# Clearing the group-norm mean/variance tile before aggregation, with the statistics semaphore's counts renumbered

A Trainium2 kernel in raw Bass, reviewed for correctness before it was run.

## The reference

~~~python
import numpy as np
import jax
import jax.numpy as jnp
def _softmax(x, axis=-1):
    return jax.nn.softmax(x, axis=axis)
def _gelu(x):
    return jax.nn.gelu(x, approximate=True)
def _silu(x):
    return jax.nn.silu(x)
def _sigmoid(x):
    return jax.nn.sigmoid(x)
def _layernorm(x, axis=-1, eps=1e-5):
    m = jnp.mean(x, axis=axis, keepdims=True)
    v = jnp.var(x, axis=axis, keepdims=True)
    return (x - m) / jnp.sqrt(v + eps)
def _scatter_add(tgt, idx, src, axis=0):
    return tgt.at[idx].add(src)
def _segment_sum(src, seg, n):
    return jax.ops.segment_sum(src, seg, n)
kernel_name = 'mk_conv_preact_d1_conv_nchw256_f8da57'
def setup_inputs(seed: int = 0):
    np.random.seed(seed)
    _w = jnp.asarray
    def _rec_inputs():
        import jax
        import jax.numpy as jnp
        _gk = jax.random.key(seed)
        x = 7.22e-05 + 1 * jax.random.normal(jax.random.fold_in(_gk, 1), (8, 256, 64, 64), jnp.float32)
        return x
    x = _rec_inputs()
    def _L0_conv_setup():
        import jax, jax.numpy as jnp
        import numpy as np
        H = 8
        DK = 64
        L = 64
        BN_EPS = 1e-05
        def calc_reindexing_tensor(l, Lr):
            x = jnp.arange(l)[:, None, None]
            i = jnp.arange(l)[None, :, None]
            r = jnp.arange(-(Lr - 1), Lr)[None, None, :]
            return ((i - x == r) & (jnp.abs(i - x) <= Lr)).astype(jnp.float32)
        key = jax.random.key(seed)
        ks = jax.random.split(key, 6)
        b, c, x, y = (8, 256, 64, 64)
        dim_hidden = H * DK
        return {'img': jax.random.normal(ks[0], (b, c, x, y), jnp.float32), 'w_qkv': jax.random.normal(ks[1], (dim_hidden * 3, c), jnp.float32) * 0.02, 'w_out': jax.random.normal(ks[2], (c, dim_hidden), jnp.float32) * 0.02, 'b_out': jnp.zeros((c,), jnp.float32), 'rel_rows': jax.random.normal(ks[3], (2 * L - 1, DK), jnp.float32), 'rel_columns': jax.random.normal(ks[4], (2 * L - 1, DK), jnp.float32), 'bn_gamma': jnp.ones((DK,), jnp.float32), 'bn_beta': jnp.zeros((DK,), jnp.float32)}
    _L0_conv_all = _L0_conv_setup()
    _L0_conv_in = {k: v for k, v in _L0_conv_all.items() if k in ('w_qkv', 'w_out', 'b_out', 'rel_rows', 'rel_columns', 'bn_gamma', 'bn_beta', )}
    del _L0_conv_all
    return {
        "x": x,
        "L0_conv_w_qkv": _L0_conv_in["w_qkv"],
        "L0_conv_w_out": _L0_conv_in["w_out"],
        "L0_conv_b_out": _L0_conv_in["b_out"],
        "L0_conv_rel_rows": _L0_conv_in["rel_rows"],
        "L0_conv_rel_columns": _L0_conv_in["rel_columns"],
        "L0_conv_bn_gamma": _L0_conv_in["bn_gamma"],
        "L0_conv_bn_beta": _L0_conv_in["bn_beta"],
    }
def reference(x, L0_conv_w_qkv, L0_conv_w_out, L0_conv_b_out, L0_conv_rel_rows, L0_conv_rel_columns, L0_conv_bn_gamma, L0_conv_bn_beta):
    import jax
    import jax.numpy as jnp
    def _L0_conv_ref(img, w_qkv, w_out, b_out, rel_rows, rel_columns, bn_gamma, bn_beta):
        import jax, jax.numpy as jnp
        import numpy as np
        H = 8
        DK = 64
        L = 64
        BN_EPS = 1e-05
        def calc_reindexing_tensor(l, Lr):
            x = jnp.arange(l)[:, None, None]
            i = jnp.arange(l)[None, :, None]
            r = jnp.arange(-(Lr - 1), Lr)[None, None, :]
            return ((i - x == r) & (jnp.abs(i - x) <= Lr)).astype(jnp.float32)
        b, c, x, y = img.shape
        m = x * y
        qkv = jnp.einsum('bcxy,oc->boxy', img, w_qkv)
        q, k, v = jnp.split(qkv, 3, axis=1)
        q = q.reshape(b * H, DK, m)
        k = k.reshape(b * H, DK, m)
        v = v.reshape(b * H, DK, m)
        k = jax.nn.softmax(k, axis=-1)
        context = jnp.einsum('ndm,nem->nde', k, v)
        content_out = jnp.einsum('nde,ndm->nem', context, q)
        content_out = content_out.reshape(b * H, DK, x, y)
        q4 = q.reshape(b * H, DK, x, y)
        v4 = v.reshape(b * H, DK, x, y)
        Ix = calc_reindexing_tensor(x, L)
        Px = jnp.einsum('xir,rd->xid', Ix, rel_rows)
        Sx = jnp.einsum('ndxy,xid->nixy', q4, Px)
        Yh = jnp.einsum('nixy,neiy->nexy', Sx, v4)
        mean = Yh.mean(axis=(0, 2, 3), keepdims=True)
        var = Yh.var(axis=(0, 2, 3), keepdims=True)
        Yh = (Yh - mean) * jax.lax.rsqrt(var + BN_EPS)
        Yh = Yh * bn_gamma[None, :, None, None] + bn_beta[None, :, None, None]
        Iy = Ix if x == y else calc_reindexing_tensor(y, L)
        Py = jnp.einsum('yir,rd->yid', Iy, rel_columns)
        Sy = jnp.einsum('ndxy,yid->nixy', q4, Py)
        rel_pos_out = jnp.einsum('nixy,nexi->nexy', Sy, Yh)
        out = content_out + rel_pos_out
        out = out.reshape(b, H * DK, x, y)
        return jnp.einsum('bcxy,oc->boxy', out, w_out) + b_out[None, :, None, None]
    def _gn(v, G=32, eps=1e-5):
        B_, C_, H_, W_ = v.shape
        g = v.reshape(B_, G, C_ // G, H_, W_)
        m = jnp.mean(g, axis=(2, 3, 4), keepdims=True)
        s = jnp.var(g, axis=(2, 3, 4), keepdims=True)
        return ((g - m) / jnp.sqrt(s + eps)).reshape(v.shape)
    def _ln_c(v, eps=1e-6):
        m = jnp.mean(v, axis=1, keepdims=True)
        s = jnp.var(v, axis=1, keepdims=True)
        return (v - m) / jnp.sqrt(s + eps)
    def _ln_t(v, eps=1e-5):
        m = jnp.mean(v, axis=-1, keepdims=True)
        s = jnp.var(v, axis=-1, keepdims=True)
        return (v - m) / jnp.sqrt(s + eps)
    def _to_tokens(v):
        B_, C_, H_, W_ = v.shape
        return v.reshape(B_, C_, H_ * W_).transpose(0, 2, 1)
    def _from_tokens(t, like):
        B_, C_, H_, W_ = like.shape
        return t.transpose(0, 2, 1).reshape(B_, C_, H_, W_)
    x = x + _L0_conv_ref(_gn(x), L0_conv_w_qkv, L0_conv_w_out, L0_conv_b_out, L0_conv_rel_rows, L0_conv_rel_columns, L0_conv_bn_gamma, L0_conv_bn_beta)
    return x
_drawn_inputs = setup_inputs
def setup_inputs(seed=0):
    import zlib
    import numpy as np
    out = dict(_drawn_inputs(seed))
    spreads = {'L0_conv_b_out': (0.0, 0.8), 'L0_conv_bn_gamma': (1.0, 0.2), 'L0_conv_bn_beta': (0.0, 0.1)}
    factors = {}
    for name, (base, spread) in spreads.items():
        noise = np.random.default_rng([zlib.crc32(name.encode()), seed]).standard_normal(out[name].shape)
        drawn = base * np.exp(spread * noise) if base else spread * noise
        out[name] = jnp.asarray(drawn.astype(out[name].dtype))
    for name, factor in factors.items():
        out[name] = (out[name] * factor).astype(out[name].dtype)
    return out
~~~

## The kernel before

This version passed the check below.

Parts that the change does not touch are left out, as marked.

~~~python
from contextlib import ExitStack
import concourse.bass as bass
from concourse import mybir
F32 = mybir.dt.float32
F16 = mybir.dt.float16
ALU = mybir.AluOpType
ACT = mybir.ActivationFunctionType
AX = mybir.AxisListType
P = 128
GN_EPS = 1e-5
BN_EPS = 1e-5
TINY = 1e-30
BANKS = 5
BANK = 512
YST = 2
YSQ = 2
def attention_kernel(nc, x, w_qkv_t, w_out_t, b_out, rel_rows_t, rel_cols_t, gamma, beta,
                     ident_in, group_in, parity_in, out):
    NB, C, H, W = x.shape
    CC = C // P
    DK = rel_rows_t.shape[0]
    HID = w_out_t.shape[0]
    HP = HID // P
    PIX = H * W
    HALF = W // 2
    NT = NB * HP
    NREL = 2 * W - 1
# ... lines 28 to 30 left out
    N_BN = float(NB * (HID // DK) * PIX)
    q_dram = nc.dram_tensor("q_scratch", (NT, 2, DK, 2, 2, H * HALF), F16, kind="Internal").ap()
    y_dram = nc.dram_tensor("y_scratch", (NT, 2, HALF, 2, H, DK), F32, kind="Internal").ap()
    c_dram = nc.dram_tensor("ctx_scratch", (NT, P, DK), F32, kind="Internal").ap()
    TERMS = ((0, 0), (0, 1), (1, 0))
    KV, Q, SX, YH = 2 * 8, 8, 8, 8
# ... lines 37 to 47 left out
    NF = len(fills)
# ... lines 49 to 51 left out
    with ExitStack() as top:
        def sb(name, shape, dt, c=top):
            return c.enter_context(nc.sbuf_tensor(name, list(shape), dt))
        def ps(name, shape, c=top):
            return c.enter_context(nc.psum_tensor(name, list(shape), F32))
        def sem(name, c=top):
            return c.enter_context(nc.semaphore(name))
# ... lines 59 to 78 left out
        with ExitStack() as st, nc.Block() as block:
# ... lines 80 to 101 left out
            @block.gpsimd
            def _(pool):
                pool.wait_ge(s_mx, 4)
                pool.partition_all_reduce(scale_all[:, :], mx[:, :], P, bass.bass_isa.ReduceOp.max).then_inc(s_all, 1)
                pool.memset(minus_half[:, :], -0.5).then_inc(s_all, 1)
            @block.vector
            def _(dve):
# ... lines 109 to 127 left out
                dve.tensor_tensor(factors[:, 2:3], scale_all[:, 0:1], scale_all[:, 2:3], ALU.mult).then_inc(s_sc, 1)
                dve.wait_ge(s_sc, 4)
                dve.tensor_tensor(factors[:, 0:1], scale_all[:, 0:1], inv_all[:, 2:3], ALU.mult).then_inc(s_sc, 1)
                dve.tensor_tensor(factors[:, 1:2], factors[:, 1:2], scale_all[:, 1:2], ALU.mult).then_inc(s_sc, 1)
                dve.tensor_tensor(factors[:, 2:3], factors[:, 2:3], scale_all[:, 3:4], ALU.mult).then_inc(s_sc, 1)
                n = 7
                for src, hi, lo, k in ((w_f, w_hi, w_lo, 0), (rr_f, rr_hi, rr_lo, 1), (rc_f, rc_hi, rc_lo, 2)):
                    s, h, l = (t[:, :, :] if k == 0 else t[:, :] for t in (src, hi, lo))
                    dve.tensor_scalar(s, s, inv_all[:, k:k + 1], None, ALU.mult).then_inc(s_sc, 1)
                    dve.wait_ge(s_sc, n + 1)
                    dve.tensor_copy(h, s).then_inc(s_sc, 1)
                    dve.wait_ge(s_sc, n + 2)
                    dve.tensor_tensor(l, s, h, ALU.subtract).then_inc(s_sc, 1)
                    n += 3
                dve.wait_ge(s_sc, n)
        with p1, nc.Block() as block:
            x_f = sb("x_f", [P, CC, PIX], F32, p1)
            x_hi = sb("x_hi", [P, CC, PIX], F16, p1)
            x_lo = sb("x_lo", [P, CC, PIX], F16, p1)
            k_f = sb("k_f", [P, HALF, P], F32, p1)
            p_hi = sb("p_hi", [P, HALF, P], F16, p1)
            p_lo = sb("p_lo", [P, HALF, P], F16, p1)
            VW = P + 2
            v_hi = sb("v_hi", [P, 2, HALF, VW], F16, p1)
            v_lo = sb("v_lo", [P, 2, HALF, VW], F16, p1)
            q_hi = sb("q_hi", [P, 2, H, HALF], F16, p1)
            q_lo = sb("q_lo", [P, 2, H, HALF], F16, p1)
            sx_hi = sb("sx_hi", [P, 2 * HALF, 2, H], F16, p1)
            sx_lo = sb("sx_lo", [P, 2 * HALF, 2, H], F16, p1)
            yst = sb("yst", [P, YST, BANK], F32, p1)
            ysq = sb("ysq", [P, YSQ, BANK], F32, p1)
            kmax_halves = sb("kmax_halves", [P, 2, P], F32, p1)
            kmax = sb("kmax", [P, P], F32, p1)
            diag = sb("diag", [P, P], F32, p1)
            negmax = sb("negmax", [P, P], F32, p1)
            colmax = sb("colmax", [P, 1], F32, p1)
            cden = sb("cden", [P, 1], F32, p1)
            cst = sb("cst", [P, DK], F32, p1)
            bn6 = sb("bn6", [P, CC, 8, 6], F32, p1)
            mv = sb("mv", [P, CC, 2], F32, p1)
            gs = sb("gs", [P, CC, 2], F32, p1)
            rstd = sb("rstd", [P, CC], F32, p1)
            nbias = sb("nbias", [P, CC], F32, p1)
            filled = sem("filled", p1)
            hi_done = sem("hi_done", p1)
            freed = sem("freed", p1)
            x_in = sem("x_in", p1)
            bn_done = sem("bn_done", p1)
            gn_sum = sem("gn_sum", p1)
            gn_root = sem("gn_root", p1)
            x_norm = sem("x_norm", p1)
            x_hi_done = sem("x_hi_done", p1)
            x_lo_a = sem("x_lo_a", p1)
            x_lo_b = sem("x_lo_b", p1)
            kmax_done = sem("kmax_done", p1)
            small = sem("small", p1)
            max_done = sem("max_done", p1)
            shifted = sem("shifted", p1)
            exp_done = sem("exp_done", p1)
            p_hi_done = sem("p_hi_done", p1)
            p_lo_done = sem("p_lo_done", p1)
            ctx_done = sem("ctx_done", p1)
            ctx_out = sem("ctx_out", p1)
            ctx_st = sem("ctx_st", p1)
            q_st = sem("q_st", p1)
            y_st = [sem(f"y_st{s}", p1) for s in range(YST)]
            sums = sem("sums", p1)
            init = sem("init", p1)
            NXC = 4
            XC = PIX // NXC
            NBN = 16 + 2 + 2 + 1 + 4 + 2
            def evacuated(b, key):
                return b * NF + (BANKS + 1 + pos[key])
            xh_kv = [t[:, :, :].rearrange("p c (k y) -> p c y k", y=HALF) for t in (x_hi, x_lo)]
            xh_q = [t[:, :, :].rearrange("p c (x g y) -> p c g x y", g=2, y=HALF) for t in (x_hi, x_lo)]
            w_kv = [t[:, :, HID:3 * HID].rearrange("p c (t n) -> p c t n", t=2) for t in (w_hi, w_lo)]
            @block.sync
            def _(sp):
                def load_x(index, nth):
                    sp.wait_ge(x_lo_a, nth * NXC)
                    sp.wait_ge(x_lo_b, nth * NXC)
                    for c in range(CC):
                        sp.dma_start(x_f[:, c, :], x_chunks[index, c]).then_inc(x_in, 16)
                load_x(0, 0)
                with sp.Fori(0, NB) as b:
                    load_x((b + 1) % NB, b + 1)
                    for hp in range(HP):
                        t = b * HP + hp
                        sp.wait_ge(freed, evacuated(b, ("q", hp, Q - 1)))
                        for part, src in enumerate((q_hi, q_lo)):
                            for g in range(2):
                                sp.dma_start(q_dram[t].rearrange("h d l g n -> l g d h n")[part, g],
                                             src[g * 64:g * 64 + 64, :, :, :].rearrange("p h x y -> p h (x y)")
                                             ).then_inc(q_st, 16)
                        for i in range(YH):
                            sp.wait_ge(freed, evacuated(b, ("yh", hp, i)))
                            for g in range(2):
                                sp.dma_start(
                                    y_dram[t, g, 4 * i:4 * i + 4].rearrange("y h x e -> x (y h) e"),
                                    yst[g * 64:g * 64 + 64, i % YST, :].rearrange("p (y e) -> p y e", e=DK)
                                    ).then_inc(y_st[i % YST], 16)
                        sp.wait_ge(ctx_out, t * 3 + 3)
                        sp.dma_start(c_dram[t], cst[:, :]).then_inc(ctx_st, 16)
                sp.wait_ge(q_st, 64 * NT)
                sp.wait_ge(ctx_st, 16 * NT)
                for s in range(YST):
                    sp.wait_ge(y_st[s], 32 * NT * YH // YST)
                sp.wait_ge(x_in, 16 * CC * (NB + 1))
            @block.tensor
            def _(pe):
                def pairs(outs, lhs, rhs, first, last, **kw):
                    for n, (a, m) in enumerate(TERMS):
                        mm = pe.matmul(outs, lhs[a], rhs[m], start=first and n == 0,
                                       stop=last and n == 2, **kw)
                    return mm
                def gn_groups(nth):
                    pe.wait_ge(bn_done, nth * NBN + 20)
                    pe.matmul(gn_ps[:, 0:4], group[:, :], mv[:, :, :].rearrange("p c k -> p (c k)"),
                              start=True, stop=True).then_inc(gn_sum, 1)
                gn_groups(0)
                with pe.Fori(0, NB) as b:
                    for n, (kind, hp, i) in enumerate(fills):
                        t = b * HP + hp
                        r = n % BANKS
                        pe.wait_ge(freed, b * NF + (n + 1))
                        if kind == "kv":
                            if hp == 0 and i == 0:
                                pe.wait_ge(x_lo_a, (b + 1) * NXC)
                                pe.wait_ge(x_lo_b, (b + 1) * NXC)
                            for j in range(2):
                                y2 = 2 * i + j
                                for c in range(CC):
                                    mm = pairs(bank[:, r, j * 256:j * 256 + 256],
                                               [s[:, c, y2] for s in xh_kv],
                                               [s[:, c, :, hp * P:hp * P + P] for s in w_kv],
                                               c == 0, c == CC - 1)
                        elif kind == "q":
                            x0, h2 = (i // 2) * 16, i % 2
                            for c in range(CC):
                                for k, (a, m) in enumerate(TERMS):
                                    for g in range(2):
                                        ww = (w_hi, w_lo)[a][:, c, hp * P + h2 * 64:hp * P + h2 * 64 + 64]
                                        mm = pe.matmul(bank[g * 64:g * 64 + 64, r, :], ww,
                                                       xh_q[m][:, c, g, x0:x0 + 16, :],
                                                       start=(c == 0 and k == 0), stop=(c == CC - 1 and k == 2))
                        elif kind == "sx":
                            if i % 2 == 0:
                                pe.wait_ge(freed, evacuated(b, ("q", hp, i + 1)))
                            for j in range(8):
                                xx = 8 * i + j
                                mm = pairs(bank[:, r, j * 64:j * 64 + 64],
                                           [s[:, 2 * (H - 1 - xx):2 * (H - 1 - xx) + P] for s in (rr_hi, rr_lo)],
                                           [s[:, :, xx, :] for s in (q_hi, q_lo)], True, True)
                        else:
                            if i == 0:
                                pe.wait_ge(freed, evacuated(b, ("sx", hp, SX - 1)))
                            for j in range(4):
                                y2 = 4 * i + j
                                for h2 in range(2):
                                    mm = pairs(bank[:, r, (2 * j + h2) * 64:(2 * j + h2) * 64 + 64],
                                               [s[:, h2 * HALF + y2, :, :].rearrange("p g x -> p (g x)") for s in (sx_hi, sx_lo)],
                                               [s[:, hp % 2, y2, h2 * 64:h2 * 64 + 64] for s in (v_hi, v_lo)],
                                               True, True)
                        mm.then_inc(filled, 1)
                        for h in range(HP):
                            if n == after_kv[h] + 2:
                                pe.wait_ge(kmax_done, (b * HP + h) * 3 + 3)
                                pe.transpose(small_ps[:, 0:P], kmax[:, :], ident[:, :]).then_inc(small, 1)
                            if n == after_kv[h] + 5:
                                pe.wait_ge(max_done, (b * HP + h) * 3 + 2)
                                pe.matmul(small_ps[:, P:2 * P], ones[:, :], diag[:, :],
                                          start=True, stop=True).then_inc(small, 1)
                        if (kind, i) == ("yh", YH - 1):
                            pe.wait_ge(p_lo_done, t * 4 + 4)
                            pe.wait_ge(ctx_out, t * 3)
                            for y2 in range(HALF):
                                for k, (a, m) in enumerate(TERMS):
                                    mm = pe.matmul(ctx_ps[:, 0:VW], (p_hi, p_lo)[a][:, y2, :],
                                                   (v_hi, v_lo)[m][:, hp % 2, y2, :],
                                                   start=(y2 == 0 and k == 0), stop=(y2 == HALF - 1 and k == 2))
                            mm.then_inc(ctx_done, 1)
                        if (kind, hp, i) == ("q", 2, 5):
                            gn_groups(b + 1)
            @block.scalar
            def _(act):
                def split_x(nth, c, piece):
                    act.wait_ge(x_norm, nth * 8 + c * NXC + piece + 1)
                    s = slice(piece * XC, piece * XC + XC)
                    act.activation(x_hi[:, c, s], x_f[:, c, s], ACT.Copy).then_inc(x_hi_done, 1)
# ... lines 317 to 319 left out
                with act.Fori(0, NB) as b:
                    for n, (kind, hp, i) in enumerate(fills):
                        t = b * HP + hp
                        src = bank[:, n % BANKS, :]
                        if kind == "kv" and i == 0:
                            act.wait_ge(p_lo_done, t * 4)
                        if kind == "q" and i == 0:
                            act.wait_ge(q_st, t * 64)
                        if kind == "yh":
                            act.wait_ge(sums, (t * YH + i) * 2 + 4)
                        act.wait_ge(filled, b * NF + (n + 1))
                        if kind == "kv":
                            v = src.rearrange("p (j t n) -> p j t n", j=2, t=2)
                            act.activation(k_f[:, 2 * i:2 * i + 2, :], v[:, :, 0, :], ACT.Copy)
                            act.activation(v_hi[:, hp % 2, 2 * i:2 * i + 2, 0:P], v[:, :, 1, :],
                                           ACT.Copy).then_inc(hi_done, 1)
                        elif kind == "q":
                            x0, h2 = (i // 2) * 16, i % 2
                            act.activation(q_hi[:, h2, x0:x0 + 16, :].rearrange("p x y -> p (x y)"), src,
                                           ACT.Copy).then_inc(hi_done, 1)
                        elif kind == "sx":
                            for g in range(2):
                                o = act.activation(sx_hi[:, :, g, 8 * i:8 * i + 8],
                                                   src.rearrange("p (x h) -> p h x", x=8),
                                                   ACT.Copy, scale=parity[:, g:g + 1])
                            o.then_inc(hi_done, 1)
                        else:
                            act.activation(ysq[:, i % YSQ, :], src, ACT.Square).then_inc(hi_done, 1)
                        for h in range(HP):
                            j = n - after_kv[h] - 8
                            if 0 <= j < 4:
                                c = (b * HP + h) * 4 + (j + 1)
                                act.wait_ge(shifted, c)
                                kk = k_f[:, 8 * j:8 * j + 8, :]
                                act.activation(kk, kk, ACT.Exp, scale=scale_all[:, 0:1]).then_inc(exp_done, 1)
                            j = n - after_kv[h] - 10
                            if 0 <= j < 4:
                                c = (b * HP + h) * 4 + (j + 1)
                                act.wait_ge(exp_done, c)
                                act.wait_ge(ctx_done, b * HP + h)
                                act.activation(p_hi[:, 8 * j:8 * j + 8, :], k_f[:, 8 * j:8 * j + 8, :],
                                               ACT.Copy).then_inc(p_hi_done, 1)
                        if kind in ("sx", "yh") and hp == HP - 1:
                            m = n - pos["sx", HP - 1, 0]
                            if m < 8:
                                split_x(b + 1, m // NXC, m % NXC)
            def context_out(dve, t):
                dve.wait_ge(ctx_done, t + 1)
                dve.wait_ge(ctx_st, t * 16)
                dve.reciprocal(cden[:, :], ctx_ps[:, P:P + 1]).then_inc(ctx_out, 1)
                dve.wait_ge(ctx_out, t * 3 + 1)
                for g in range(2):
                    s = slice(g * 64, g * 64 + 64)
                    dve.tensor_scalar(cst[s, :], ctx_ps[s, g * 64:g * 64 + 64], cden[s, 0:1], factors[s, 0:1],
                                      ALU.mult, ALU.mult).then_inc(ctx_out, 1)
            @block.vector
            def _(dve):
                dve.memset(v_hi[:, 0, :, P:VW], 1.0).then_inc(init, 1)
                dve.memset(v_hi[:, 1, :, P:VW], 1.0).then_inc(init, 1)
                dve.memset(v_lo[:, 0, :, P:VW], 0.0).then_inc(init, 1)
                dve.memset(v_lo[:, 1, :, P:VW], 0.0).then_inc(init, 1)
                dve.memset(colmax[:, :], 0.0).then_inc(freed, BANKS)
                def gn_stats(nth, k):
                    c, j = k // 8, k % 8
                    if k % 8 == 0:
                        dve.wait_ge(x_in, nth * 16 * CC + 16 * CC)
                    dve.bn_stats(bn6[:, c, j, :], x_f[:, c, j * 512:j * 512 + 512]).then_inc(bn_done, 1)
                def gn_channels(nth):
                    base = nth * NBN
                    dve.wait_ge(bn_done, base + 16)
                    for c in range(CC):
                        dve.bn_aggr(mv[:, c, :], bn6[:, c, :, :].rearrange("p a b -> p (a b)")).then_inc(bn_done, 1)
                    dve.wait_ge(bn_done, base + 18)
                    for c in range(CC):
                        dve.scalar_tensor_tensor(mv[:, c, 1:2], mv[:, c, 0:1], mv[:, c, 0:1], mv[:, c, 1:2],
                                                 ALU.mult, ALU.add).then_inc(bn_done, 1)
                def gn_scale(nth):
                    base = nth * NBN + 20
                    dve.wait_ge(gn_sum, nth + 1)
                    dve.tensor_copy(gs[:, :, :].rearrange("p c k -> p (c k)"), gn_ps[:, 0:4]).then_inc(bn_done, 1)
                    dve.wait_ge(bn_done, base + 1)
                    dve.tensor_tensor(rstd[:, :], gs[:, :, 0], gs[:, :, 0], ALU.mult).then_inc(bn_done, 1)
                    dve.wait_ge(bn_done, base + 2)
                    dve.tensor_tensor(rstd[:, :], gs[:, :, 1], rstd[:, :], ALU.subtract).then_inc(bn_done, 1)
                    dve.wait_ge(bn_done, base + 3)
                    dve.tensor_scalar(rstd[:, :], rstd[:, :], 0.0, None, ALU.max).then_inc(bn_done, 1)
                    dve.wait_ge(bn_done, base + 4)
                    dve.tensor_scalar(rstd[:, :], rstd[:, :], GN_EPS, None, ALU.add).then_inc(bn_done, 1)
                def gn_bias(nth):
                    base = nth * NBN + 20
                    dve.wait_ge(gn_root, nth + 1)
                    dve.tensor_tensor(nbias[:, :], gs[:, :, 0], rstd[:, :], ALU.mult).then_inc(bn_done, 1)
                    dve.wait_ge(bn_done, base + 6)
                    dve.tensor_scalar(nbias[:, :], nbias[:, :], -1.0, None, ALU.mult).then_inc(bn_done, 1)
                def gn_apply(nth, k):
                    c, j = k // NXC, k % NXC
                    if k == 0:
                        dve.wait_ge(bn_done, nth * NBN + NBN)
                    s = x_f[:, c, j * XC:j * XC + XC]
                    dve.tensor_scalar(s, s, rstd[:, c:c + 1], nbias[:, c:c + 1],
                                      ALU.mult, ALU.add).then_inc(x_norm, 1)
                def split_x(nth, j):
                    dve.wait_ge(x_hi_done, nth * 8 + (j + 1))
                    s = slice(j * XC, j * XC + XC)
                    dve.tensor_tensor(x_lo[:, 0, s], x_f[:, 0, s], x_hi[:, 0, s], ALU.subtract).then_inc(x_lo_a, 1)
                for k in range(16):
                    gn_stats(0, k)
                gn_channels(0)
                gn_scale(0)
                gn_bias(0)
                for k in range(8):
                    gn_apply(0, k)
                for j in range(NXC):
                    split_x(0, j)
                with dve.Fori(0, NB) as b:
                    for n, (kind, hp, i) in enumerate(fills):
                        t = b * HP + hp
                        src = bank[:, n % BANKS, :]
                        if kind == "yh":
                            dve.wait_ge(y_st[i % YST], (t * (YH // YST) + i // YST) * 32)
                            dve.wait_ge(sums, (t * YH + i) * 2 + 4)
                        dve.wait_ge(hi_done, b * NF + (n + 1))
                        if kind == "kv":
                            v = src.rearrange("p (j t n) -> p j t n", j=2, t=2)
                            dve.tensor_tensor(v_lo[:, hp % 2, 2 * i:2 * i + 2, 0:P], v[:, :, 1, :],
                                              v_hi[:, hp % 2, 2 * i:2 * i + 2, 0:P], ALU.subtract).then_inc(freed, 1)
                            if i % 8 == 7:
                                j = i // 8
                                dve.tensor_reduce(kmax_halves[:, j, :],
                                                  k_f[:, 16 * j:16 * j + 16, :].rearrange("p y c -> p c y"),
                                                  AX.X, ALU.max).then_inc(kmax_done, 1)
                            if i == KV - 1:
                                dve.wait_ge(kmax_done, t * 3 + 2)
                                dve.tensor_reduce(kmax[:, :], kmax_halves[:, :, :].rearrange("p y c -> p c y"),
                                                  AX.X, ALU.max).then_inc(kmax_done, 1)
                            if hp == 2:
                                gn_stats(b + 1, i)
                            if hp == 3 and i < 8:
                                gn_apply(b + 1, i)
                        elif kind == "q":
                            x0, h2 = (i // 2) * 16, i % 2
                            dve.tensor_tensor(q_lo[:, h2, x0:x0 + 16, :].rearrange("p x y -> p (x y)"), src,
                                              q_hi[:, h2, x0:x0 + 16, :].rearrange("p x y -> p (x y)"),
                                              ALU.subtract).then_inc(freed, 1)
                            if (hp, i) == (2, 3):
                                gn_channels(b + 1)
                            if (hp, i) == (2, 7):
                                gn_scale(b + 1)
                        elif kind == "sx":
                            if (hp, i) == (2, 4):
                                gn_bias(b + 1)
                            for g in range(2):
                                s = slice(8 * i, 8 * i + 8)
                                o = dve.scalar_tensor_tensor(sx_lo[:, :, g, s],
                                                             src.rearrange("p (x h) -> p h x", x=8),
                                                             parity[:, g:g + 1], sx_hi[:, :, g, s],
                                                             ALU.mult, ALU.subtract)
                            o.then_inc(freed, 1)
                        else:
                            dve.tensor_copy(yst[:, i % YST, :], src).then_inc(freed, 1)
                        for h in range(HP):
                            th = b * HP + h
                            if n == after_kv[h] + 3:
                                dve.wait_ge(small, th * 2 + 1)
                                dve.tensor_reduce(colmax[:, :], small_ps[:, 0:P], AX.X, ALU.max,
                                                  negate=True).then_inc(max_done, 1)
                                dve.wait_ge(max_done, th * 3 + 1)
                                dve.tensor_scalar(diag[:, :], ident[:, :], colmax[:, 0:1], None,
                                                  ALU.mult).then_inc(max_done, 1)
                            if n == after_kv[h] + 6:
                                dve.wait_ge(small, th * 2 + 2)
                                dve.tensor_copy(negmax[:, :], small_ps[:, P:2 * P]).then_inc(max_done, 1)
                            j = n - after_kv[h] - 11
                            if 0 <= j < 4:
                                dve.wait_ge(p_hi_done, th * 4 + (j + 1))
                                s = slice(8 * j, 8 * j + 8)
                                dve.tensor_tensor(p_lo[:, s, :], k_f[:, s, :], p_hi[:, s, :],
                                                  ALU.subtract).then_inc(p_lo_done, 1)
                        if (kind, i) == ("q", 4) and hp > 0:
                            context_out(dve, b * HP + (hp - 1))
                        if (kind, hp) in (("sx", HP - 1), ("yh", HP - 1)):
                            m = n - pos["sx", HP - 1, 0] - 1
                            if 0 <= m < NXC:
                                split_x(b + 1, m)
                    context_out(dve, b * HP + (HP - 1))
            @block.gpsimd
            def _(pool):
                def split_x(nth, j):
                    pool.wait_ge(x_hi_done, nth * 8 + (NXC + j + 1))
                    s = slice(j * XC, j * XC + XC)
                    pool.tensor_tensor(x_lo[:, 1, s], x_f[:, 1, s], x_hi[:, 1, s], ALU.subtract).then_inc(x_lo_b, 1)
                def gn_power(nth):
                    pool.wait_ge(bn_done, nth * NBN + 25)
                    pool.tensor_tensor(rstd[:, :], rstd[:, :], minus_half[:, 0:CC], ALU.pow).then_inc(gn_root, 1)
                def shift(t, j):
                    if j == 0:
                        pool.wait_ge(max_done, t * 3 + 3)
                    kk = k_f[:, 8 * j:8 * j + 8, :]
                    pool.tensor_tensor(kk, kk, negmax[:, :].unsqueeze(1).to_broadcast([P, 8, P]),
                                       ALU.add).then_inc(shifted, 1)
                def take_sums(b, hp, i):
                    u = (b * HP + hp) * YH + i
                    pool.wait_ge(freed, evacuated(b, ("yh", hp, i)))
                    pool.wait_ge(sums, u * 2 + 5)
                    pool.tensor_tensor(acc[:, 0, :], acc[:, 0, :], yst[:, i % YST, :], ALU.add).then_inc(sums, 1)
                    pool.wait_ge(sums, u * 2 + 6)
                    pool.tensor_tensor(acc[:, 1, :], acc[:, 1, :], ysq[:, i % YSQ, :], ALU.add).then_inc(sums, 1)
                pool.memset(acc[:, :, :], 0.0).then_inc(sums, 6)
                gn_power(0)
                for j in range(NXC):
                    split_x(0, j)
                with pool.Fori(0, NB) as b:
                    for hp in range(HP):
                        if hp > 0:
                            for i in range(YH - 2):
                                take_sums(b, hp - 1, i)
                        for j in range(4):
                            shift(b * HP + hp, j)
                        if hp > 0:
                            for i in range(YH - 2, YH):
                                take_sums(b, hp - 1, i)
                        if hp == 2:
                            gn_power(b + 1)
                    for j in range(NXC):
                        split_x(b + 1, j)
                    for i in range(YH):
                        take_sums(b, HP - 1, i)
        SY, RO, PR = 8, 8, CC * 8
        fills2 = [("sy", 0, i) for i in range(SY)]
        for hp in range(HP):
            for i in range(RO):
                if hp + 1 < HP:
                    fills2.append(("sy", hp + 1, i))
                fills2.append(("ro", hp, i))
        fills2 += [("pr", 0, i) for i in range(PR)]
        NF2 = len(fills2)
        assert NF2 % BANKS == 0
        pos2 = {f: n for n, f in enumerate(fills2)}
        YC = 4
        XY = H // YC
        XS = 4
        with ExitStack() as p2, nc.Block() as block:
            q2 = sb("q2", [P, 2, 2, 2, H, HALF], F16, p2)
            y_f = sb("y_f", [P, YC, XY, DK], F32, p2)
            yb_hi = sb("yb_hi", [P, H, 2, DK], F16, p2)
            yb_lo = sb("yb_lo", [P, H, 2, DK], F16, p2)
            sy_hi = sb("sy_hi", [P, 2, H, W], F16, p2)
            sy_lo = sb("sy_lo", [P, 2, H, W], F16, p2)
            o_hi = sb("o_hi", [P, HP, PIX], F16, p2)
            o_lo = sb("o_lo", [P, HP, PIX], F16, p2)
            wo_f = sb("wo_f2", [P, HP, C], F32, p2)
            wo_hi = sb("wo_hi", [P, HP, C], F16, p2)
            wo_lo = sb("wo_lo", [P, HP, C], F16, p2)
            c_f = sb("c_f", [P, DK], F32, p2)
            cb_hi = sb("cb_hi", [P, 2, 2, DK], F16, p2)
            cb_lo = sb("cb_lo", [P, 2, 2, DK], F16, p2)
            x_res = sb("x_res", [P, XS, BANK], F32, p2)
            bias = sb("bias", [P, CC], F32, p2)
            gam = sb("gam", [P, DK], F32, p2)
            bet = sb("bet", [P, DK], F32, p2)
            st = sb("st", [P, 2, DK], F32, p2)
            mean = sb("mean", [P, DK], F32, p2)
            var = sb("var", [P, DK], F32, p2)
# ... lines 583 to 602 left out
            NSTAT = 12
# ... lines 604 to 803 left out
            @block.gpsimd
            def _(pool):
                pool.wait_ge(stat, 7)
                pool.tensor_tensor(var[:, :], var[:, :], minus_half[:, :], ALU.pow).then_inc(root, 1)
                pool.wait_ge(stat, 11)
                with pool.Fori(0, NT) as t:
                    for c in range(YC):
                        yy = y_f[:, c, :, :]
                        pool.wait_ge(y_in[c], t * 16 + 16)
                        pool.tensor_tensor(yy, yy, y_mul[:, :].unsqueeze(1).to_broadcast([P, XY, DK]),
                                           ALU.mult).then_inc(y_norm, 1)
                        pool.wait_ge(y_norm, t * (2 * YC) + (2 * c + 1))
                        pool.tensor_tensor(yy, yy, y_add[:, :].unsqueeze(1).to_broadcast([P, XY, DK]),
                                           ALU.add).then_inc(y_norm, 1)
def kernel(x, L0_conv_w_qkv, L0_conv_w_out, L0_conv_b_out, L0_conv_rel_rows, L0_conv_rel_columns,
# ... lines 819 to 836 left out
    args = [nc.dram_tensor(n, a.shape, mybir.dt.from_np(a.dtype), kind="ExternalInput").ap()
            for n, a in arrays.items()]
    out = nc.dram_tensor("out", arrays["x"].shape, F32, kind="ExternalOutput").ap()
# ... lines 840 to 843 left out
~~~

## The change

The group-norm path now sets both channel-chunk rows of `mv` to zero before `bn_aggr` fills them, so each image's aggregation starts from a known state. The two memsets join the existing `bn_done` sequence on the vector engine, which grows from 27 to 29 increments per image. The later thresholds in `gn_groups`, `gn_scale`, `gn_bias` and `gn_power` move up by two, and `gn_apply` follows through `NBN`.

~~~diff
--- before.py
+++ after.py
@@ -194,9 +194,9 @@
             sums = sem("sums", p1)
             init = sem("init", p1)
             NXC = 4
             XC = PIX // NXC
-            NBN = 16 + 2 + 2 + 1 + 4 + 2
+            NBN = 16 + 2 + 2 + 2 + 1 + 4 + 2
             def evacuated(b, key):
                 return b * NF + (BANKS + 1 + pos[key])
             xh_kv = [t[:, :, :].rearrange("p c (k y) -> p c y k", y=HALF) for t in (x_hi, x_lo)]
             xh_q = [t[:, :, :].rearrange("p c (x g y) -> p c g x y", g=2, y=HALF) for t in (x_hi, x_lo)]
@@ -240,9 +240,9 @@
                         mm = pe.matmul(outs, lhs[a], rhs[m], start=first and n == 0,
                                        stop=last and n == 2, **kw)
                     return mm
                 def gn_groups(nth):
-                    pe.wait_ge(bn_done, nth * NBN + 20)
+                    pe.wait_ge(bn_done, nth * NBN + 22)
                     pe.matmul(gn_ps[:, 0:4], group[:, :], mv[:, :, :].rearrange("p c k -> p (c k)"),
                               start=True, stop=True).then_inc(gn_sum, 1)
                 gn_groups(0)
                 with pe.Fori(0, NB) as b:
@@ -386,16 +386,19 @@
                     dve.bn_stats(bn6[:, c, j, :], x_f[:, c, j * 512:j * 512 + 512]).then_inc(bn_done, 1)
                 def gn_channels(nth):
                     base = nth * NBN
                     dve.wait_ge(bn_done, base + 16)
+                    dve.memset(mv[:, 0, :], 0.0).then_inc(bn_done, 1)
+                    dve.wait_ge(bn_done, base + 17)
+                    dve.memset(mv[:, 1, :], 0.0).then_inc(bn_done, 1)
                     for c in range(CC):
                         dve.bn_aggr(mv[:, c, :], bn6[:, c, :, :].rearrange("p a b -> p (a b)")).then_inc(bn_done, 1)
-                    dve.wait_ge(bn_done, base + 18)
+                    dve.wait_ge(bn_done, base + 20)
                     for c in range(CC):
                         dve.scalar_tensor_tensor(mv[:, c, 1:2], mv[:, c, 0:1], mv[:, c, 0:1], mv[:, c, 1:2],
                                                  ALU.mult, ALU.add).then_inc(bn_done, 1)
                 def gn_scale(nth):
-                    base = nth * NBN + 20
+                    base = nth * NBN + 22
                     dve.wait_ge(gn_sum, nth + 1)
                     dve.tensor_copy(gs[:, :, :].rearrange("p c k -> p (c k)"), gn_ps[:, 0:4]).then_inc(bn_done, 1)
                     dve.wait_ge(bn_done, base + 1)
                     dve.tensor_tensor(rstd[:, :], gs[:, :, 0], gs[:, :, 0], ALU.mult).then_inc(bn_done, 1)
@@ -405,9 +408,9 @@
                     dve.tensor_scalar(rstd[:, :], rstd[:, :], 0.0, None, ALU.max).then_inc(bn_done, 1)
                     dve.wait_ge(bn_done, base + 4)
                     dve.tensor_scalar(rstd[:, :], rstd[:, :], GN_EPS, None, ALU.add).then_inc(bn_done, 1)
                 def gn_bias(nth):
-                    base = nth * NBN + 20
+                    base = nth * NBN + 22
                     dve.wait_ge(gn_root, nth + 1)
                     dve.tensor_tensor(nbias[:, :], gs[:, :, 0], rstd[:, :], ALU.mult).then_inc(bn_done, 1)
                     dve.wait_ge(bn_done, base + 6)
                     dve.tensor_scalar(nbias[:, :], nbias[:, :], -1.0, None, ALU.mult).then_inc(bn_done, 1)
@@ -508,9 +511,9 @@
                     pool.wait_ge(x_hi_done, nth * 8 + (NXC + j + 1))
                     s = slice(j * XC, j * XC + XC)
                     pool.tensor_tensor(x_lo[:, 1, s], x_f[:, 1, s], x_hi[:, 1, s], ALU.subtract).then_inc(x_lo_b, 1)
                 def gn_power(nth):
-                    pool.wait_ge(bn_done, nth * NBN + 25)
+                    pool.wait_ge(bn_done, nth * NBN + 27)
                     pool.tensor_tensor(rstd[:, :], rstd[:, :], minus_half[:, 0:CC], ALU.pow).then_inc(gn_root, 1)
                 def shift(t, j):
                     if j == 0:
                         pool.wait_ge(max_done, t * 3 + 3)
~~~

## The check

The check is the build for the chip, then a run in the instruction-level simulator with its race detector on. The run must end, and the outputs must be finite and agree with the reference within bounds. The ways it can end:

A. it passes
B. a data race: two accesses to the same memory (SBUF, PSUM or DRAM) that nothing orders, a PSUM bank conflict among them
C. a semaphore race: a wait that different increments can meet, or an increment or clear that is not ordered with a wait and can change what the wait sees
D. deadlock or hang: instructions wait on each other for ever, whether the build finds the cycle, the simulator stops, or the run times out
E. NaN or inf turns up in an output or on the way
F. wrong values: finite, but they differ from the reference by more than the check allows
G. a read of memory that was never written or still holds another tile's data, or an access out of bounds
H. the build refuses the kernel: no space, an operand or instruction that the hardware rules do not allow, or a check of the builder such as low-precision accumulation
I. the chip stops the program with an error

## The review, before the run

**Semaphore counts.** Per image, `bn_done` now receives 16 from `gn_stats`, 2 from the memsets (18), 2 from `bn_aggr` (20) and 2 from `scalar_tensor_tensor` (22). `gn_scale` adds 5 (27) and `gn_bias` adds 2 (29). `NBN = 16 + 2 + 2 + 2 + 1 + 4 + 2` is 29.

- PE waits for `nth * NBN + 22`, after both variance fixes: correct.
- `gn_scale` uses base 22, so its waits at base+1 to base+4 are 23 to 26: correct.
- `gn_power` waits for 27, after the epsilon add: correct.
- `gn_bias` waits for base+6 = 28, after the first `nbias` write: correct.
- `gn_apply` waits for `nth * NBN + NBN`, after the second: correct.

Only the vector engine increments `bn_done`, in program order. No wait can be met by a foreign increment. The final value is 29·9 = 261, and other semaphores here already go far higher.

**Deadlock.** `gn_channels(b + 1)` still runs at ("q", 2, 3), before PE's `gn_groups(b + 1)` at ("q", 2, 5). `gn_scale` still follows at ("q", 2, 7). The new wait at base+17 is met by the memset just before it. Nothing circular appears.

**`mv` across images.** PE reads `mv` in `gn_groups(nth)`. The next image's memset comes after `dve.wait_ge(gn_sum, nth + 1)` in `gn_scale(nth)`, so the cross-engine reuse is ordered.

**`mv` inside one image.** With base = 0, the vector engine issues:

1. wait 16, then memset `mv[:, 0, :]`, giving 17;
2. wait 17, then memset `mv[:, 1, :]`, giving 18;
3. `bn_aggr` into `mv[:, 0, :]`, giving 19;
4. `bn_aggr` into `mv[:, 1, :]`, giving 20;
5. wait 20, then the two `scalar_tensor_tensor` instructions.

Row 0 is safe: `dve.wait_ge(bn_done, base + 17)` proves its memset complete before its `bn_aggr` issues.

Row 1 is not covered. Its memset is the increment to 18, and nothing waits for 18 before `bn_aggr` writes the same 8 bytes per partition. The next wait is at 20, after both aggregations. The two writes to `mv[:, 1, :]` therefore have only program order between them.

The Trainium skill's VectorE page says that the drain after each vector op does not serve as a data-visibility fence. It also reports that one intervening op removed the stale reads measured on silicon. The row-0 `bn_aggr` stands between the two writes, so real values would probably be right. A detector that builds order from semaphores gives no credit for that.

The rest of the kernel supports the stricter reading. `take_sums` waits for `u * 2 + 6` even with another pool instruction in between. ACT waits on its own `exp_done` with several ACT instructions in between. Outside PE, no visible same-engine overlap is left without a wait. Those cases are mostly read-after-write, so a checker that accepts in-order write-after-write on one engine remains possible.

**Other places.** `bn6` is read after the wait at 16 and rewritten only after later waits. The `rstd`, `gs` and `nbias` chains keep their waits. The memsets write fp32 `[P, 2]` slices in SBUF, which is legal. PSUM use does not change.

**Numerics and initialisation.** `bn_aggr` overwrites both columns of each row, so the zeros do not reach the result in program order. If the row-1 memset did land late, the mean and variance of channels 128 to 255 would be zeroed.

**Least trusted place.** `dve.memset(mv[:, 1, :], 0.0).then_inc(bn_done, 1)` followed by the `c = 1` `bn_aggr` with no wait for base+18. It already occurs in the prologue call `gn_channels(0)`.

Chances: A 0.31, B 0.63, C 0.01, D 0.01, E 0.005, F 0.015, G 0.01, H 0.005, I 0.005.

Forecast: B.

## The result

The version failed with a data race.

~~~text
RaceCondition: Single-core race (core 0)
WRITE(mv) without proper synchronization with prior op WRITE(mv) which is DVE instruction #50, but this WRITE is only synchronized with DVE instructions through #49.
Prior Instruction I-5583 : DVE Memset wait:S[bn_done]>=17 out=[dt.float32@mv_set+2:[[4, 128], [1, 2]]] mode=Const constant=0  update:S[bn_done]++1
Current Instruction I-5585 : DVE BNStatsAggregate out=[dt.float32@mv_set+2:[[4, 128], [1, 2]]] in=[dt.float32@bn6_set+48:[[96, 128], [1, 48]]]  update:S[bn_done]++1
~~~

## The repair

A later version passed the same check. Against the failing version:

~~~diff
--- before.py
+++ after.py
@@ -159,18 +159,19 @@
             kmax_halves = sb("kmax_halves", [P, 2, P], F32, p1)
             kmax = sb("kmax", [P, P], F32, p1)
             diag = sb("diag", [P, P], F32, p1)
             negmax = sb("negmax", [P, P], F32, p1)
             colmax = sb("colmax", [P, 1], F32, p1)
             cden = sb("cden", [P, 1], F32, p1)
             cst = sb("cst", [P, DK], F32, p1)
             bn6 = sb("bn6", [P, CC, 8, 6], F32, p1)
             mv = sb("mv", [P, CC, 2], F32, p1)
+            spare = sb("spare", [P, 2], F32, p1)
             gs = sb("gs", [P, CC, 2], F32, p1)
             rstd = sb("rstd", [P, CC], F32, p1)
             nbias = sb("nbias", [P, CC], F32, p1)
             filled = sem("filled", p1)
             hi_done = sem("hi_done", p1)
             freed = sem("freed", p1)
             x_in = sem("x_in", p1)
             bn_done = sem("bn_done", p1)
             gn_sum = sem("gn_sum", p1)
@@ -189,19 +190,19 @@
             ctx_done = sem("ctx_done", p1)
             ctx_out = sem("ctx_out", p1)
             ctx_st = sem("ctx_st", p1)
             q_st = sem("q_st", p1)
             y_st = [sem(f"y_st{s}", p1) for s in range(YST)]
             sums = sem("sums", p1)
             init = sem("init", p1)
             NXC = 4
             XC = PIX // NXC
-            NBN = 16 + 2 + 2 + 2 + 1 + 4 + 2
+            NBN = 16 + 1 + 2 + 2 + 1 + 4 + 2
             def evacuated(b, key):
                 return b * NF + (BANKS + 1 + pos[key])
             xh_kv = [t[:, :, :].rearrange("p c (k y) -> p c y k", y=HALF) for t in (x_hi, x_lo)]
             xh_q = [t[:, :, :].rearrange("p c (x g y) -> p c g x y", g=2, y=HALF) for t in (x_hi, x_lo)]
             w_kv = [t[:, :, HID:3 * HID].rearrange("p c (t n) -> p c t n", t=2) for t in (w_hi, w_lo)]
             @block.sync
             def _(sp):
                 def load_x(index, nth):
                     sp.wait_ge(x_lo_a, nth * NXC)
@@ -235,19 +236,19 @@
                 sp.wait_ge(x_in, 16 * CC * (NB + 1))
             @block.tensor
             def _(pe):
                 def pairs(outs, lhs, rhs, first, last, **kw):
                     for n, (a, m) in enumerate(TERMS):
                         mm = pe.matmul(outs, lhs[a], rhs[m], start=first and n == 0,
                                        stop=last and n == 2, **kw)
                     return mm
                 def gn_groups(nth):
-                    pe.wait_ge(bn_done, nth * NBN + 22)
+                    pe.wait_ge(bn_done, nth * NBN + 21)
                     pe.matmul(gn_ps[:, 0:4], group[:, :], mv[:, :, :].rearrange("p c k -> p (c k)"),
                               start=True, stop=True).then_inc(gn_sum, 1)
                 gn_groups(0)
                 with pe.Fori(0, NB) as b:
                     for n, (kind, hp, i) in enumerate(fills):
                         t = b * HP + hp
                         r = n % BANKS
                         pe.wait_ge(freed, b * NF + (n + 1))
                         if kind == "kv":
@@ -381,41 +382,39 @@
                 dve.memset(colmax[:, :], 0.0).then_inc(freed, BANKS)
                 def gn_stats(nth, k):
                     c, j = k // 8, k % 8
                     if k % 8 == 0:
                         dve.wait_ge(x_in, nth * 16 * CC + 16 * CC)
                     dve.bn_stats(bn6[:, c, j, :], x_f[:, c, j * 512:j * 512 + 512]).then_inc(bn_done, 1)
                 def gn_channels(nth):
                     base = nth * NBN
                     dve.wait_ge(bn_done, base + 16)
-                    dve.memset(mv[:, 0, :], 0.0).then_inc(bn_done, 1)
-                    dve.wait_ge(bn_done, base + 17)
-                    dve.memset(mv[:, 1, :], 0.0).then_inc(bn_done, 1)
+                    dve.memset(spare[:, 0:2], 0.0).then_inc(bn_done, 1)
                     for c in range(CC):
                         dve.bn_aggr(mv[:, c, :], bn6[:, c, :, :].rearrange("p a b -> p (a b)")).then_inc(bn_done, 1)
-                    dve.wait_ge(bn_done, base + 20)
+                    dve.wait_ge(bn_done, base + 19)
                     for c in range(CC):
                         dve.scalar_tensor_tensor(mv[:, c, 1:2], mv[:, c, 0:1], mv[:, c, 0:1], mv[:, c, 1:2],
                                                  ALU.mult, ALU.add).then_inc(bn_done, 1)
                 def gn_scale(nth):
-                    base = nth * NBN + 22
+                    base = nth * NBN + 21
                     dve.wait_ge(gn_sum, nth + 1)
                     dve.tensor_copy(gs[:, :, :].rearrange("p c k -> p (c k)"), gn_ps[:, 0:4]).then_inc(bn_done, 1)
                     dve.wait_ge(bn_done, base + 1)
                     dve.tensor_tensor(rstd[:, :], gs[:, :, 0], gs[:, :, 0], ALU.mult).then_inc(bn_done, 1)
                     dve.wait_ge(bn_done, base + 2)
                     dve.tensor_tensor(rstd[:, :], gs[:, :, 1], rstd[:, :], ALU.subtract).then_inc(bn_done, 1)
                     dve.wait_ge(bn_done, base + 3)
                     dve.tensor_scalar(rstd[:, :], rstd[:, :], 0.0, None, ALU.max).then_inc(bn_done, 1)
                     dve.wait_ge(bn_done, base + 4)
                     dve.tensor_scalar(rstd[:, :], rstd[:, :], GN_EPS, None, ALU.add).then_inc(bn_done, 1)
                 def gn_bias(nth):
-                    base = nth * NBN + 22
+                    base = nth * NBN + 21
                     dve.wait_ge(gn_root, nth + 1)
                     dve.tensor_tensor(nbias[:, :], gs[:, :, 0], rstd[:, :], ALU.mult).then_inc(bn_done, 1)
                     dve.wait_ge(bn_done, base + 6)
                     dve.tensor_scalar(nbias[:, :], nbias[:, :], -1.0, None, ALU.mult).then_inc(bn_done, 1)
                 def gn_apply(nth, k):
                     c, j = k // NXC, k % NXC
                     if k == 0:
                         dve.wait_ge(bn_done, nth * NBN + NBN)
                     s = x_f[:, c, j * XC:j * XC + XC]
@@ -506,19 +505,19 @@
                                 split_x(b + 1, m)
                     context_out(dve, b * HP + (HP - 1))
             @block.gpsimd
             def _(pool):
                 def split_x(nth, j):
                     pool.wait_ge(x_hi_done, nth * 8 + (NXC + j + 1))
                     s = slice(j * XC, j * XC + XC)
                     pool.tensor_tensor(x_lo[:, 1, s], x_f[:, 1, s], x_hi[:, 1, s], ALU.subtract).then_inc(x_lo_b, 1)
                 def gn_power(nth):
-                    pool.wait_ge(bn_done, nth * NBN + 27)
+                    pool.wait_ge(bn_done, nth * NBN + 26)
                     pool.tensor_tensor(rstd[:, :], rstd[:, :], minus_half[:, 0:CC], ALU.pow).then_inc(gn_root, 1)
                 def shift(t, j):
                     if j == 0:
                         pool.wait_ge(max_done, t * 3 + 3)
                     kk = k_f[:, 8 * j:8 * j + 8, :]
                     pool.tensor_tensor(kk, kk, negmax[:, :].unsqueeze(1).to_broadcast([P, 8, P]),
                                        ALU.add).then_inc(shifted, 1)
                 def take_sums(b, hp, i):
                     u = (b * HP + hp) * YH + i
~~~

## Which parts matter

Each of these was run through the same check:

- the repair without its part at lines 198 to 198 (from `NBN = 16 + 2 + 2 + 2 + 1 + 4 + 2`) of the failing version: deadlocked ("DeadlockException: Deadlock detected! / simulate(): machine quiescent with 29 timeline(s) still parked — deadlock: /   core 0 I-140: parked on SemWait { wait: SyncWait { sync_type: semaphore, id: 114, ant_name: Some("x_lo_a"), wait_mode: sem_ge_reg, wait_value: None, wait_reg: Some("SP_tmp_137") }, receive_overhead_ns: 0 }")
- the repair without its part at lines 244 to 244 (from `pe.wait_ge(bn_done, nth * NBN + 22)`) of the failing version: deadlocked ("DeadlockException: Deadlock detected! / simulate(): machine quiescent with 34 timeline(s) still parked — deadlock: /   core 0 I-140: parked on SemWait { wait: SyncWait { sync_type: semaphore, id: 114, ant_name: Some("x_lo_a"), wait_mode: sem_ge_reg, wait_value: None, wait_reg: Some("SP_tmp_137") }, receive_overhead_ns: 0 }")
- the repair without its part at lines 400 to 400 (from `base = nth * NBN + 22`) of the failing version: deadlocked ("DeadlockException: Deadlock detected! / simulate(): machine quiescent with 30 timeline(s) still parked — deadlock: /   core 0 I-140: parked on SemWait { wait: SyncWait { sync_type: semaphore, id: 114, ant_name: Some("x_lo_a"), wait_mode: sem_ge_reg, wait_value: None, wait_reg: Some("SP_tmp_137") }, receive_overhead_ns: 0 }")
- the repair without its part at lines 412 to 515 (from `base = nth * NBN + 22`) of the failing version: deadlocked ("DeadlockException: Deadlock detected! / simulate(): machine quiescent with 30 timeline(s) still parked — deadlock: /   core 0 I-140: parked on SemWait { wait: SyncWait { sync_type: semaphore, id: 114, ant_name: Some("x_lo_a"), wait_mode: sem_ge_reg, wait_value: None, wait_reg: Some("SP_tmp_137") }, receive_overhead_ns: 0 }")
- only the part of the repair at lines 168 to 168 (from `gs = sb("gs", [P, CC, 2], F32, p1)`) of the failing version: failed with a data race, as before
- only the part of the repair at lines 198 to 198 (from `NBN = 16 + 2 + 2 + 2 + 1 + 4 + 2`) of the failing version: failed with a data race, as before

## Why

**The fault.** In `gn_channels` the failing version writes each row of `mv` twice before the wait at `base + 20`, first by a memset and then by `bn_aggr`. With `base = 0` the vector engine issues:

1. `dve.wait_ge(bn_done, base + 16)`, then the memset of `mv[:, 0, :]`, which raises `bn_done` to 17;
2. `dve.wait_ge(bn_done, base + 17)`, then the memset of `mv[:, 1, :]`, which raises it to 18;
3. `bn_aggr` into row 0 (19);
4. `bn_aggr` into row 1 (20);
5. `dve.wait_ge(bn_done, base + 20)`.

The wait at 17 proves that the row-0 memset is complete, so step 3 is ordered after it. No wait for 18 stands before step 4. The row-1 memset and the row-1 `bn_aggr` therefore have only program order between them.

**The message.** The prior write is at `mv_set+2`, two fp32 elements per partition, which is `mv[:, 1, :]`. The current write covers the same two elements and reads `bn6_set+48`, which is 8 × 6 elements in, so `c = 1`. The memset is DVE instruction #50. The later write is synchronized only through #49, which is the row-0 memset proved by the wait at 17. The printed threshold 17 equals `0 * 29 + 17`, so this is the prologue call `gn_channels(0)`. The checker gave no credit for program order, nor for the row-0 `bn_aggr` standing between the two writes.

**What removes it.** The deciding lines are those in `gn_channels`: both memsets of `mv` and the wait between them go, and one memset of `spare` takes their place. Each row of `mv` then has one writer before the wait at 19, so the unordered pair no longer exists. This is a cure, because the overlap is gone. The memset of `spare` contributes nothing to the result, since no line shown reads `spare`. This hunk was not run alone or left out alone.

**The other lines.** Declaring `spare` alone left the race as before, and so did changing `NBN` alone. The remaining edits renumber the thresholds for one increment fewer per image, 28 instead of 29. None of the four parts left out in the runs could be spared with the new count (`gn_bias` and `gn_power` were left out together):

- With `NBN` left at 29, `gn_apply(0, 0)` waits for 29 when only 28 increments have come.
- With `gn_groups` left at 22, PE waits for the 22nd increment. That is the `tensor_copy` in `gn_scale`, which the vector engine reaches only after its earlier wait on PE's `gn_sum`.
- With the base in `gn_scale` left at 22, its first wait on `bn_done` is 23, after only 22 increments.
- With `gn_bias` and `gn_power` left unchanged, Pool waits for 27 when 26 have come. The vector engine's next increment lies behind its wait for Pool's `gn_root`.

All four runs deadlocked. The printed park on `x_lo_a` is downstream: the sync engine waits for pieces of x that never get normalised. The identity of the first stuck wait comes from this arithmetic, since only one parked entry is printed.

**Not settled.** A `dve.wait_ge(bn_done, base + 18)` before the `bn_aggr` loop, with all counts of the failing version kept, should order the pair. It was not run. Dropping the additions altogether gives the version before, which passed.

## On a chip

The evidence shows only the checker objecting. The Trainium skill's VectorE page says the drain after a vector op is not a data-visibility fence, but its measurements are read-after-write, and one intervening op removed the stale reads. Here the hazard is write-after-write with one op between, so harm on a chip is neither shown nor ruled out; a memset that landed late would zero the mean and variance of channels 128 to 255.

## The review in hindsight

The forecast was right, and so was the place. The deciding step was to list the increments one by one and ask which write each wait proves: "Its memset is the increment to 18, and nothing waits for 18 before `bn_aggr` writes the same 8 bytes per partition." The tool says the same, with #50 as the memset and #49 as the last synchronized instruction.

The review also treated the correct renumbering as a separate question, so balanced counts did not hide the missing order. It kept 0.31 for a checker that accepts in-order writes on one engine. The code shown could not exclude that, and the run did. No real flaw stands out.

## What to carry to other kernels

When an initialising write is added in front of an existing one, check that a wait covers that very write, even on the same engine and with another instruction between. On a counter that one engine alone raises in order, a wait for count n says nothing about a write whose increment comes after the nth; here 17 covered row 0 and left row 1 open. Total counts can balance everywhere while one pair of writes stays unordered. When an increment is added to or removed from a shared counter, every later threshold and the per-trip stride must move with it; here, with one increment removed, each of the four parts of the renumbering that was left out in a run deadlocked.
